# A change to a kernel

A Trainium2 kernel in Tile. Each change is traced through the code before it is run; then its result is given, and at the end why.

## The inputs

From the reference program:

~~~python
kernel_name = 'mk_pixart_seq_d1_seqx_r2_67aa4b'
~~~

The reference program's inputs, by name, type and shape:

~~~text
x: float32 [16, 1024, 512]
ctx_1024: float32 [16, 64, 512]
cond_1024: float32 [16, 512]
L0_xcond_Wq: float32 [512, 512]
L0_xcond_bq: float32 [512]
L0_xcond_Wkv: float32 [512, 1024]
L0_xcond_bkv: float32 [1024]
L0_xcond_Wp: float32 [512, 512]
L0_xcond_bp: float32 [512]
L0_xcond_Wss_q: float32 [512, 1024]
L0_xcond_bss_q: float32 [1024]
L0_xcond_Wss_kv: float32 [512, 1024]
L0_xcond_bss_kv: float32 [1024]
~~~

## The kernel

This version passes the check below. Parts that the changes do not touch are left out, as marked.

~~~python
import math
from contextlib import ExitStack
import concourse.bass as bass
import concourse.tile as tile
from concourse import mybir
from concourse._compat import with_exitstack
from concourse.masks import make_identity
F32 = mybir.dt.float32
AF = mybir.ActivationFunctionType
ALU = mybir.AluOpType
AX = mybir.AxisListType
PSUM = bass.MemoryType.PSUM
P = 128
EPS = 1e-5
@with_exitstack
def cross_attention_block(
    ctx: ExitStack,
    tc: tile.TileContext,
    x: bass.AP,
    context: bass.AP,
    cond: bass.AP,
    w_q: bass.AP,
    b_q: bass.AP,
    w_kv: bass.AP,
    b_kv: bass.AP,
    w_p: bass.AP,
    b_p: bass.AP,
    w_ss_q: bass.AP,
    b_ss_q: bass.AP,
    w_ss_kv: bass.AP,
    b_ss_kv: bass.AP,
    out: bass.AP,
):
    nc = tc.nc
    B, LQ, H = x.shape
    LKV = context.shape[1]
    NH = 16
    DH = H // NH
    NC = H // P
    HPC = P // DH
    TB = 512
    NT = TB // P
    BPB = LQ // TB
    NB = B * BPB
    NJ = TB // 32
    HK = LKV // 2
    SCALE = 1.0 / math.sqrt(DH)
    assert H == 512 and 2 * LKV == P and BPB == 2 and NC == 4 and HPC == 4 and B == 16
    const = ctx.enter_context(tc.tile_pool(name="const", bufs=1))
    xpool = ctx.enter_context(tc.tile_pool(name="xpool", bufs=2))
    hpool = ctx.enter_context(tc.tile_pool(name="hpool", bufs=1))
    qpool = ctx.enter_context(tc.tile_pool(name="qpool", bufs=2))
    big = ctx.enter_context(tc.tile_pool(name="big", bufs=1))
    rpool = ctx.enter_context(tc.tile_pool(name="rpool", bufs=1))
    opool = ctx.enter_context(tc.tile_pool(name="opool", bufs=1))
    kvpool = ctx.enter_context(tc.tile_pool(name="kvpool", bufs=1))
    wpool = ctx.enter_context(tc.tile_pool(name="wpool", bufs=1))
    dram = ctx.enter_context(tc.tile_pool(name="dram", bufs=2, space=bass.MemoryType.DRAM))
    small = ctx.enter_context(tc.tile_pool(name="small", bufs=3))
    ps_s = ctx.enter_context(tc.tile_pool(name="ps_s", bufs=2, space=PSUM))
    ps_m = ctx.enter_context(tc.tile_pool(name="ps_m", bufs=1, space=PSUM))
    ctx.enter_context(tc.manual_schedule())
    nc.scalar.preload_act_table_set("natural_log_exp_and_others")
    ring = [0, 1, 2, 3]
    def bank(name, k=None):
        if k is None:
            k = ring.pop(0)
            ring.append(k)
        return ps_m.tile([P, TB], F32, tag=f"mm{k}", name=name)
    early = opool.tile([P, NC, TB], F32, tag="ot", name="early").rearrange("p c n -> p (c n)")
    room = [0]
    def early_tile(p, n):
        room[0] += n
        return early[:p, room[0] - n : room[0]]
    c_sb = early_tile(B, H)
    nc.sync.dma_start(c_sb, cond)
    x_tiles, r_tiles = {}, {}
    def rows_of(a, i):
        b, s = divmod(i, BPB)
        return a[b, s * TB : (s + 1) * TB, :].rearrange("(t p) h -> p t h", p=P)
    GROUPS = {"A": 0, "B": 1}
    PER = B // len(GROUPS)
    def load_x(i):
        t = xpool.tile([P, NT, H], F32, tag="x", name=f"x_{i}")
        nc.sync.dma_start(t, context_rows(i) if i in GROUPS else rows_of(x, i))
        x_tiles[i] = t
    def context_rows(i):
        b = GROUPS[i] * PER
        rows = context[b : b + PER].rearrange("b k h -> (b k) h")
        return rows.rearrange("(t p) h -> p t h", p=P)
    def load_first(k):
        if k == 0:
            x_tiles["A"] = xpool.tile([P, NT, H], F32, tag="x", name="x_A")
        nc.sync.dma_start(x_tiles["A"][:, k, :], context_rows("A")[:, k, :])
    def load_residual(i):
        tag = "r" if i < NB - 1 else "x"
        r = xpool.tile([P, NT, H], F32, tag=tag, name=f"r_{i}")
        nc.sync.dma_start(r, rows_of(x, i))
        r_tiles[i] = r
    w_ss = {}
    SS_HOMES = {
        ("kv", 0): (big, "big0"),
        ("kv", 1): (big, "big1"),
        ("q", 0): (rpool, "spread"),
        ("q", 1): (qpool, "wq"),
    }
    def load_scale_shift(name, w, j):
        pool, tag = SS_HOMES[name, j]
        t = pool.tile([P, NC, H], F32, tag=tag, name=f"wss_{name}_{j}")
        half = H // 2
        if (name, j) == ("kv", 0):
            rows = w.rearrange("(c p) (h o) -> p c h o", p=P, h=2)
            for c in range(NC):
                nc.sync.dma_start(
                    t[:, c, :].rearrange("p (h o) -> p h o", h=2), rows[:, c, :, :half]
                )
        else:
            for h in range(2):
                at = h * H + j * half
                nc.sync.dma_start(
                    t[:, :, h * half : (h + 1) * half],
                    w[:, at : at + half].rearrange("(c p) o -> p c o", p=P),
                )
        w_ss[name, j] = t
    NBR = 6 * NC
    brow = [early_tile(2 * NC, P), early_tile(NBR - 2 * NC, P)]
    BIASES = (((b_ss_kv, 2 * NC),), ((b_ss_q, 2 * NC), (b_q, NC), (b_kv[0:H], NC)))
    def load_biases(k):
        at = 0
        for src, n in BIASES[k]:
            nc.sync.dma_start(brow[k][at : at + n, :], src.rearrange("(r f) -> r f", f=P))
            at += n
    w_k_sb = big.tile([P, NC, H], F32, tag="big3", name="w_k_sb")
    wv_sums = xpool.tile([P, 4, NC // 2, H // 2], F32, tag="r", name="wv_sums")
    w_v_sb = xpool.tile([P, NC, H], F32, tag="r", name="w_v_sb")
    def load_context_weights(j, m):
        t = (w_k_sb, w_v_sb)[j]
        half = H // 2
        at = j * H + m * half
        nc.sync.dma_start(
            t[:, :, m * half : (m + 1) * half],
            w_kv[:, at : at + half].rearrange("(c p) o -> p c o", p=P),
        )
    w_q_sb = const.tile([P, NC, H], F32, name="w_q_sb")
    def load_query_weights():
        nc.sync.dma_start(w_q_sb, w_q.rearrange("(c p) o -> p c o", p=P))
    b_v_sb = opool.tile([P, H], F32, tag="s1", name="b_v_sb")
    def load_value_bias():
        b = b_kv[H : 2 * H].rearrange("(o h) -> o h", o=1)
        nc.sync.dma_start(b_v_sb, b.to_broadcast([P, H]))
    b_p_sb = const.tile([P, H], F32, name="b_p_sb")
    w_p_sb = const.tile([P, NC, H], F32, name="w_p_sb")
    def load_projection_bias():
        nc.sync.dma_start(b_p_sb, b_p.rearrange("(o h) -> o h", o=1).to_broadcast([P, H]))
    def load_projection():
        nc.sync.dma_start(w_p_sb, w_p.rearrange("(c p) o -> p c o", p=P))
    load_first(0)
    load_first(1)
    load_scale_shift("kv", w_ss_kv, 0)
    ident = const.tile([P, P], F32, name="ident")
    make_identity(nc, ident)
    eps_sb = const.tile([P, 1], F32, name="eps_sb")
    nc.vector.memset(eps_sb, EPS)
    ln_half = const.tile([P, 1], F32, name="ln_half")
    nc.vector.memset(ln_half, -math.log(2.0))
    BW = 32
    WARM = 34
    silu_t = early_tile(P, NC * BW).rearrange("p (c b) -> p c b", c=NC)
    nc.vector.memset(silu_t, 0.0)
    pc = bank("pc", 0)
    for c in range(NC):
        nc.tensor.transpose(
            pc[:, c * B : (c + 1) * B], c_sb[:, c * P : (c + 1) * P], ident[:B, :B]
        )
    pcv = pc[:, : NC * B].rearrange("p (c b) -> p c b", c=NC)
    den = early_tile(P, NC * B).rearrange("p (c b) -> p c b", c=NC)
    nc.scalar.activation(den, pcv, AF.Exp, scale=-1.0)
    nc.vector.tensor_scalar_add(den, den, 1.0)
    nc.vector.reciprocal(den, den)
    nc.vector.tensor_tensor(silu_t[:, :, :B], pcv, den, ALU.mult)
    bias_t = const.tile([P, NBR], F32, name="bias_t")
    bq_t = bias_t[:, 4 * NC : 5 * NC]
    bk_t = bias_t[:, 5 * NC : 6 * NC]
    def biases(k):
        n = (2 * NC, 4 * NC)[k]
        pb = bank("pb", 1)
        nc.tensor.transpose(pb[:, :n], brow[k], ident[:n, :n])
        if k == 0:
            nc.vector.tensor_copy(bias_t[:, 2 * NC : 4 * NC], pb[:, :n])
        else:
            nc.vector.tensor_copy(bias_t[:, : 2 * NC], pb[:, : 2 * NC])
            nc.vector.tensor_copy(bias_t[:, 4 * NC :], pb[:, 2 * NC : n])
        at = 2 * NC if k == 0 else 0
        nc.vector.tensor_scalar_add(bias_t[:, at : at + NC], bias_t[:, at : at + NC], 1.0)
    ss, pss_tiles = {}, {}
    spares = {}
    def spare(name, half):
        if half == 0:
            spares[name] = ps_s.tile([P, 2, TB], F32, tag="s", name=name)
        return spares[name][:, half, :]
    def scale_shift_rows(name, h):
        if h == 0:
            pss_tiles[name] = [bank(f"ps{k}_kv", 2 + k) if name == "kv" else spare("ss_q", k) for k in range(2)]
        pss = pss_tiles[name][0]
        for c in range(NC):
            for p in range(NC):
                nc.tensor.matmul(
                    pss[32 * p : 32 * p + 32, h * P : (h + 1) * P],
                    lhsT=silu_t[:, c, :],
                    rhs=w_ss[name, h][:, c, p * P : (p + 1) * P],
                    start=(c == 0),
                    stop=(c == NC - 1),
                    skip_group_check=True,
                )
    ssr = {}
    def scale_shift_taken(name, h, n=1):
        ssr[name, h] = early_tile(P, n * P)
        nc.vector.tensor_copy(ssr[name, h], pss_tiles[name][0][:, h * P : (h + n) * P])
    def scale_shift(name, off, h, n=1):
        rows = ssr.pop((name, h))
        pst = pss_tiles[name][1]
        if h == 0:
            ss[name] = const.tile([P, 2 * NC, BW], F32, name=f"ss_{name}")
        for k in range(n):
            j = h + k
            nc.tensor.transpose(
                pst[:, j * P : (j + 1) * P], rows[:, k * P : (k + 1) * P], ident
            )
        for j in range(h, h + n):
            both_ = ss[name].rearrange("p (e j c) b -> p e j c b", e=2, j=2)[:, :, j]
            bias = bias_t[:, off : off + 2 * NC].rearrange("p (e j c) -> p e j c", e=2, j=2)
            nc.vector.tensor_tensor(
                both_,
                pst[:, j * P : (j + 1) * P].rearrange("p (e c b) -> p e c b", e=2, c=2),
                bias[:, :, j].unsqueeze(3).to_broadcast([P, 2, 2, BW]),
                ALU.add,
            )
    def row_stats(mv, r):
        bs = small.tile([P, 6], F32, tag="bs", name="bs")
        nc.vector.bn_stats(bs, r)
        nc.vector.bn_aggr(mv, bs)
    def rstd_of(mv, n, apart):
        rstd = small.tile([P, 2, NT], F32, tag="rstdq", name="rstdq")[:, :, :n]
        work = small.tile([P, 4, NT], F32, tag="workq", name="workq")[:, :, :n]
        half, w, ve, minus = (work[:, k, :] for k in range(4))
        mean, var = mv[:, :, 0], mv[:, :, 1]
        nc.scalar.activation(half, var, AF.Ln, bias=eps_sb)
        nc.scalar.activation(half, half, AF.Exp, scale=-0.5, bias=ln_half)
        if apart:
            nc.scalar.activation(w, half, AF.Square, scale=2.0)
            nc.scalar.activation(ve, var, AF.Identity, bias=eps_sb)
            nc.scalar.mul(minus, mean, -1.0)
            nc.gpsimd.tensor_tensor(w, ve, w, ALU.mult)
            nc.gpsimd.tensor_scalar(w, w, -1.0, 3.0, ALU.mult, ALU.add)
            nc.gpsimd.tensor_tensor(rstd[:, 0, :], w, half, ALU.mult)
            nc.gpsimd.tensor_tensor(rstd[:, 1, :], rstd[:, 0, :], minus, ALU.mult)
        else:
            tt = nc.vector.scalar_tensor_tensor
            tt(w, half, -4.0, half, ALU.mult, ALU.mult)
            tt(w, var, EPS, w, ALU.add, ALU.mult)
            tt(rstd[:, 0, :], w, 3.0, half, ALU.add, ALU.mult)
            tt(rstd[:, 1, :], rstd[:, 0, :], -1.0, mean, ALU.mult, ALU.mult)
        return rstd
    q_mv, q_rstd = {}, {}
    def q_stats(i, ts=range(NT)):
        if ts[0] == 0:
            q_mv[i] = small.tile([P, NT, 2], F32, tag="mvq", name=f"mvq_{i}")
        for t in ts:
            row_stats(q_mv[i][:, t, :], x_tiles[i][:, t, :])
    def q_scale(i):
        q_rstd[i] = rstd_of(q_mv.pop(i), NT, True)
    def first_scale(h):
        q_rstd["A", h] = rstd_of(q_mv["A"][:, 2 * h : 2 * h + 2, :], 2, False)
    def normalise(dst, src, rstd, j):
        nc.scalar.activation(
            dst, src, AF.Identity, bias=rstd[:, 1, j : j + 1], scale=rstd[:, 0, j : j + 1]
        )
    def hidden(i, ts):
        for t in ts:
            row = x_tiles[i][:, t, :]
            rstd, k = (q_rstd["A", t // 2], t % 2) if i == "A" else (q_rstd[i], t)
            if i == "A" and t % 2 == 0:
                nc.vector.tensor_scalar(
                    row, row, rstd[:, 0, k : k + 1], rstd[:, 1, k : k + 1], ALU.mult, ALU.add
                )
            else:
                normalise(row, row, rstd, k)
    def residual(i, ts=range(NT)):
        for t in ts:
            nc.gpsimd.tensor_add(r_tiles[i][:, t, :], r_tiles[i][:, t, :], b_p_sb)
    k_tiles, v_tiles = {}, {}
    xt_tiles, qt_tiles, ht_tiles = {}, {}, {}
    def turn(i, ts):
        if ts[0] == 0:
            ht_tiles[i] = hpool.tile([P, 4, NC, NT, 32], F32, tag="ht", name=f"ht_{i}")
        for t in ts:
            nc.vector.transpose(
                ht_tiles[i][:, :, :, t, :].rearrange("p k c b -> p c k b"),
                x_tiles[i][:, t, :].rearrange("p (c k b) -> p c k b", c=NC, k=4),
            )
        if ts[-1] == NT - 1:
            x_tiles.pop(i)
    def features_tile(i):
        if i in GROUPS:
            pool, tag = (big, "big0") if i == "A" else (qpool, "vb")
            t = pool.tile([P, NC, TB], F32, tag=tag, name=f"xk_{i}", bufs=1)
        else:
            t = qpool.tile([P, 4, NC, NT * 32], F32, tag="xt", name=f"xt_{i}")
        xt_tiles[i] = t
        return t
    def move(i, two=False):
        ht = ht_tiles.pop(i)
        xt = features_tile(i)
        for k in range(4):
            for g in range(4):
                (nc.gpsimd if two and g % 2 else nc.sync).dma_start(
                    xt[32 * k : 32 * k + 32, g],
                    ht[32 * g : 32 * g + 32, k].rearrange("p c t b -> p c (t b)"),
                )
    def turned_features(i, t):
        if t == 0:
            features_tile(i)
        if t < 2:
            spares[i, t] = ps_s.tile([P, 2, TB], F32, tag="s", name=f"pxk_{i}_{t}")
        turned[i, t] = spares[i, t % 2][:, t // 2, :]
        for c in range(NC):
            nc.tensor.transpose(
                turned[i, t][:, c * P : (c + 1) * P], x_tiles[i][:, t, c * P : (c + 1) * P], ident
            )
    turned = {}
    def modulated(i, k, n, eng):
        t = 2 * n if eng is nc.vector else 2 * n + 1
        for c in (2 * k, 2 * k + 1):
            for j in range(2):
                b = GROUPS[i] * PER + 2 * t + j
                at = c * P + j * LKV
                src = turned[i, t][:, at : at + LKV]
                dst = xt_tiles[i][:, c, t * P + j * LKV : t * P + (j + 1) * LKV]
                scale = ss["kv"][:, c, b : b + 1]
                shift = ss["kv"][:, NC + c, b : b + 1]
                if eng is nc.vector:
                    eng.tensor_scalar(dst, src, scale, shift, ALU.mult, ALU.add)
                else:
                    eng.activation(dst, src, AF.Identity, scale=scale, bias=shift)
    pxt = []
    def turned_products():
        features_tile(0)
        pxt.extend(spare(f"pxt_{c // 2}", c % 2) for c in range(NC))
        for t in range(NT):
            for c in range(NC):
                nc.tensor.transpose(
                    pxt[c][:, t * P : (t + 1) * P], x_tiles[0][:, t, c * P : (c + 1) * P], ident
                )
        x_tiles.pop(0)
    def turned_scaled(c):
        nc.scalar.activation(
            xt_tiles[0][:, :, c].rearrange("p g (t b) -> p t g b", t=NT),
            pxt[c].rearrange("p (t g b) -> p t g b", t=NT, g=4),
            AF.Identity,
            scale=ss["q"][:, c, 0:1],
            bias=ss["q"][:, NC + c, 0:1],
        )
    def scale_features(i, cs=range(NC)):
        xt, b = xt_tiles[i], i // BPB
        for c in cs:
            nc.scalar.activation(
                xt[:, :, c, :],
                xt[:, :, c, :],
                AF.Identity,
                scale=ss["q"][:, c, b : b + 1],
                bias=ss["q"][:, NC + c, b : b + 1],
            )
    HO, HT, HC = H // 2, TB // 2, NC // 2
    wsums, xsums = {}, {}
    def column_half(w, m, k):
        return w[:, k * HC : (k + 1) * HC, m * HO : (m + 1) * HO]
    def column_sums(name, w, tile_, steps=range(4), eng=nc.gpsimd):
        t = wsums[name] = tile_
        for k in steps:
            a, b, op = (
                (column_half(w, 1, 0), column_half(w, 1, 1), ALU.add),
                (t[:, 0], column_half(w, 0, 0), ALU.subtract),
                (column_half(w, 0, 0), column_half(w, 1, 0), ALU.subtract),
                (column_half(w, 0, 1), t[:, 1], ALU.subtract),
            )[k]
            eng.tensor_tensor(t[:, k], a, b, op)
    def feature_half(i, k, n):
        if i in GROUPS:
            return xt_tiles[i][:, k * HC : (k + 1) * HC, n * HT : (n + 1) * HT]
        return xt_tiles[i][:, 2 * n : 2 * n + 2, k * HC : (k + 1) * HC, :]
    def feature_sums(i, eng=nc.gpsimd, steps=range(4)):
        if i in GROUPS:
            if i not in xsums:
                pool, tag = (big, "big1") if i == "A" else (opool, "ot")
                xsums[i] = pool.tile([P, 4, HC, HT], F32, tag=tag, name=f"xk_sums_{i}")
        else:
            if "q" not in xsums:
                xsums["q"] = qpool.tile([P, 4, 2, HC, P], F32, tag="wq", name="xt_sums")
            xsums[i] = xsums["q"]
        t = xsums[i]
        b12 = feature_half(i, 0, 1)
        for k in steps:
            dst, a, b = (
                (t[:, 0], feature_half(i, 1, 1), b12),
                (b12, b12, feature_half(i, 0, 0)),
                (t[:, 1], feature_half(i, 1, 1), b12),
                (t[:, 2], feature_half(i, 1, 0), t[:, 1]),
            )[k]
            eng.tensor_tensor(dst, a, b, ALU.subtract)
    CONTEXT_BANKS = {
# ... lines 411 to 416 left out
    def operands(i, name, n):
        w, ws, t = {"q": w_q_sb, "k": w_k_sb, "v": w_v_sb}[name], wsums.get(name), xsums.get(i)
        return {
            1: lambda: (column_half(w, 0, 0), feature_half(i, 0, 0)),
            2: lambda: (column_half(w, 0, 1), feature_half(i, 1, 0)),
            3: lambda: (ws[:, 3], feature_half(i, 1, 1)),
            4: lambda: (column_half(w, 1, 1), t[:, 2]),
            5: lambda: (ws[:, 0], feature_half(i, 0, 1)),
            6: lambda: (ws[:, 1], t[:, 1]),
            7: lambda: (ws[:, 2], t[:, 0]),
        }[n]()
    def seven(i, name, n, banks):
# ... lines 429 to 431 left out
        if new:
            qa[name, k] = bank(f"p{name}_{i}_{n}", banks[k])
        acc_ = qa[name, k]
        for m in range(2):
            for c in range(HC):
# ... lines 437 to 441 left out
                else:
                    lhsT, rhs = a[:, c, m * P : (m + 1) * P], x[:, :, c, :]
                    out_ = out_.rearrange("p (g n) -> p g n", g=2)
                nc.tensor.matmul(
                    out_,
                    lhsT=lhsT,
# ... lines 448 to 452 left out
    def seed(i, name, banks):
        qa[name, 1] = bank(f"p{name}_{i}_2", banks[1])
        nc.scalar.copy(qa[name, 1], qa[name, 0])
    OUTS = {1: (0, 0, 0), 2: (1, 0, 0), 6: (0, 1, 0), 7: (1, 1, 1), 3: (0, 0, 1)}
    ADDS = {2: (1, 0, 0), 5: (0, 1, 1), 4: (1, 1, 0)}
    def query_product(i, n):
        seven(i, "q", n, (0, 1))
    def query_seed(i):
        seed(i, "q", (0, 1))
    def places(dst, name, h, k, o):
        pq = qa[name, k][:, o % 2 * HT : (o % 2 + 1) * HT]
        dst = dst[:, o, :].rearrange("p (t g b) -> p g t b", t=NT, g=4)
        return (
            pq.rearrange("p (g t b) -> p g t b", g=2, t=NT),
            dst[:, 2 * h : 2 * h + 2],
        )
    def query_out(i, n):
        k, m, h = OUTS[n]
        if n == 2:
            qt_tiles[i] = qpool.tile([P, NC, TB], F32, tag="qt", name=f"qt_{i}", bufs=1)
        for o in (2 * m, 2 * m + 1):
            src, dst = places(qt_tiles[i], "q", h, k, o)
            nc.scalar.activation(dst, src, AF.Identity, bias=bq_t[:, o : o + 1])
    def query_added(i, n):
        k, m, h = ADDS[n]
        for o in (2, 3):
            src, dst = places(qt_tiles[i], "q", h, k, o)
            nc.vector.tensor_tensor(dst, src, dst, ALU.add)
    K_all = {g: kvpool.tile([P, NC, TB], F32, tag=f"K{g}", name=f"K_{g}") for g in GROUPS}
    V_all = {g: kvpool.tile([P, PER, 2, P], F32, tag=f"V{g}", name=f"V_{g}") for g in GROUPS}
    for g, at in GROUPS.items():
        for bl in range(PER):
            k_tiles[at * PER + bl] = K_all[g][:, :, bl * LKV : (bl + 1) * LKV]
            v_tiles[at * PER + bl] = V_all[g][:, bl]
    def key_out(i, n):
        k, m, h = OUTS[n]
        for o in (2 * m, 2 * m + 1):
            src = qa["k", k][:, o % 2 * HT : (o % 2 + 1) * HT]
            dst = K_all[i][:, o, h * HT : (h + 1) * HT]
            nc.scalar.activation(dst, src, AF.Identity, bias=bk_t[:, o : o + 1])
    def key_added(i, n):
        k, m, h = ADDS[n]
        src = qa["k", k].rearrange("p (o n) -> p o n", o=2)
        dst = K_all[i][:, 2 * m : 2 * m + 2, h * HT : (h + 1) * HT]
        nc.vector.tensor_tensor(dst, src, dst, ALU.add)
    stages = {}
    def value_places(i, m, h, k):
        if i not in stages:
            stages[i] = wpool.tile([P, NT, H], F32, tag="WT", name=f"stage_{i}")
        dst = stages[i][:, 2 * h : 2 * h + 2, m * HO : (m + 1) * HO]
        return qa["v", k].rearrange("p (t f) -> p t f", t=2), dst
    def value_out(i, n):
        k, m, h = OUTS[n]
        src, dst = value_places(i, m, h, k)
        b = b_v_sb[:, m * HO : (m + 1) * HO]
        nc.vector.tensor_tensor(dst, src, b.unsqueeze(1).to_broadcast([P, 2, HO]), ALU.add)
    def value_added(i, n):
        k, m, h = ADDS[n]
        src, dst = value_places(i, m, h, k)
        nc.vector.tensor_tensor(dst, src, dst, ALU.add)
    def value_move(i, m):
        for c in (2 * m, 2 * m + 1):
            for j in range(2):
                for z in range(2):
                    at = j * LKV + z * HK
                    nc.sync.dma_start(
                        V_all[i][32 * c : 32 * c + 32, j::2, z, :],
                        stages[i][at : at + HK, :, c * P : (c + 1) * P],
                    )
    def context_product(i, name, n):
        seven(i, name, n, CONTEXT_BANKS[i, name])
    def context_out(i, name, n):
        if i != "A" and n == 1:
            seed(i, name, CONTEXT_BANKS[i, name])
        elif n in OUTS and (i, n) != ("A", 2):
            (key_out if name == "k" else value_out)(i, n)
        else:
            (key_added if name == "k" else value_added)(i, n)
    s_tiles, m_tiles = {}, {}
    s_banks = {}
    def score_products(i, z):
        kt, qt = k_tiles[i // BPB], qt_tiles[i]
        pss = [ps_s.tile([P, 2, TB], F32, tag="s", name=f"ps_{i}_{z}_{e}") for e in range(2)]
        for r in range(HPC):
            rows = slice(32 * r, 32 * r + 32)
            for c in range(NC):
                nc.tensor.matmul(
                    pss[r // 2][32 * c : 32 * c + 32, r % 2, :],
                    lhsT=kt[rows, c, z * HK : (z + 1) * HK],
                    rhs=qt[rows, c, :],
                    start=True,
                    stop=True,
                )
        if z == 0:
            m_tiles[i] = small.tile([P, 2, HPC, NJ], F32, tag="m2", name=f"m2_{i}")
        if i < NB - 1:
            pool, tag = big, f"big{i % 2 * 2 + z}"
        else:
            pool, tag = ((hpool, "ht"), (qpool, "xt"))[z]
        s_tiles[i, z] = pool.tile([P, HPC, TB], F32, tag=tag, name=f"s_{i}_{z}")
        s_banks[i, z] = pss
    def maximum(i, z, e):
        nc.vector.tensor_reduce(
            m_tiles[i][:, z, 2 * e : 2 * e + 2, :],
            s_banks[i, z][e].rearrange("p r (j a) -> p r j a", a=32),
            AX.X,
            ALU.max,
            apply_transpose=True,
        )
    def copied(i, z, e):
        nc.scalar.copy(s_tiles[i, z][:, 2 * e : 2 * e + 2, :], s_banks[i, z][e])
    def scores(i, z, crossed=False):
        score_products(i, z)
        maximum(i, z, 0)
        copied(i, z, 1 if crossed else 0)
        maximum(i, z, 1)
        copied(i, z, 0 if crossed else 1)
    def both(dst, src, op):
        nc.vector.tensor_reduce(dst, src.rearrange("p z r j -> p (r j) z"), AX.X, op)
    def spread(i, src, name, other=False):
        if other:
            t = qpool.tile([P, 4, NC, NT * 32], F32, tag="xt", name=name)
            t = t.rearrange("p g c n -> p (g c n)")
        else:
            t = rpool.tile([P, HPC * TB], F32, tag="spread", name=name)
        nc.vector.transpose(t, src.unsqueeze(2).to_broadcast([P, HPC * NJ, 32]))
        return t.rearrange("p (r q) -> p r q", r=HPC)
    mb_tiles = {}
    def maxima(i):
        m = small.tile([P, HPC * NJ], F32, tag="m", name=f"m_{i}")
        both(m, m_tiles.pop(i), ALU.max)
        mb_tiles[i] = spread(i, m, f"mb_{i}", other=i == NB - 1)
    def subtract(i, eng=nc.gpsimd, zs=(0, 1)):
        for z in zs:
            eng.tensor_tensor(s_tiles[i, z], s_tiles[i, z], mb_tiles[i], ALU.subtract)
    l_tiles = {}
    def weights(i, z):
        p = s_tiles[i, z]
        nc.scalar.activation(p, p, AF.Exp, scale=SCALE)
    def sums(i, z):
        if z == 0:
            l_tiles[i] = small.tile([P, 2, HPC, NJ], F32, tag="l2", name=f"l2_{i}", bufs=1)
        nc.vector.tensor_reduce(
            l_tiles[i][:, z],
            s_tiles[i, z].rearrange("p r (j a) -> p r j a", a=32),
            AX.X,
            ALU.add,
            apply_transpose=True,
        )
    vb_tiles = {}
    def inverse(i):
        v = small.tile([P, HPC * NJ], F32, tag="v", name=f"v_{i}")
        both(v, l_tiles.pop(i), ALU.add)
        nc.vector.reciprocal(v, v)
        vb_tiles[i] = spread(i, v, f"vb_{i}", other=i == NB - 1)
    def divide(i, eng=nc.gpsimd):
        vb = vb_tiles.pop(i)
        for z in range(2):
            eng.tensor_tensor(s_tiles[i, z], s_tiles[i, z], vb, ALU.mult)
    sum_tiles, lt_tiles, vt_rows = {}, {}, {}
    def total(i):
        pool, tag = (xpool, "x") if i == NB - 2 else (big, f"big{(i + 1) % 2 * 2}")
        t = pool.tile([P, HPC, TB], F32, tag=tag, name=f"sum_{i}")
        nc.gpsimd.tensor_tensor(t, s_tiles[i, 0], s_tiles[i, 1], ALU.add)
        sum_tiles[i] = t
    def row_total(i):
        lt_tiles[i] = small.tile([P, HPC, NJ], F32, tag="lt", name=f"lt_{i}")
        nc.vector.tensor_reduce(
            lt_tiles[i],
            sum_tiles.pop(i).rearrange("p r (j a) -> p r j a", a=32),
            AX.X,
            ALU.add,
            apply_transpose=True,
        )
    def halves_total(i):
        lt_tiles[i] = small.tile([P, HPC, NJ], F32, tag="lt", name=f"lt_{i}")
        both(lt_tiles[i].rearrange("p r j -> p (r j)"), l_tiles.pop(i), ALU.add)
    def inverse_rows(i):
        lt = lt_tiles.pop(i)
        nc.vector.reciprocal(lt, lt)
        v = small.tile([P, NC, NJ], F32, tag="vr", name=f"vr_{i}")
        d = dram.tile([NC, 32, HPC, NJ], F32, tag="lt", name=f"ltd_{i}")
        nc.sync.dma_start(d.rearrange("c a r j -> (c a) r j"), lt)
        for r in range(HPC):
            nc.sync.dma_start(v[32 * r : 32 * r + 32], d[:, :, r, :].rearrange("c a j -> a c j"))
        vt_rows[i] = v
    def spread_rows(i):
        v = vt_rows.pop(i).rearrange("p c j -> p (c j)")
        t = qpool.tile([P, NC, TB], F32, tag="vb", name=f"vb_{i}", bufs=1)
        nc.vector.transpose(
            t.rearrange("p c q -> p (c q)"), v.unsqueeze(2).to_broadcast([P, NC * NJ, 32])
        )
        vb_tiles[i] = t
    def divided(i):
        vb = vb_tiles.pop(i)
        pool, tag = (big, "big2") if i == NB - 2 else (opool, "ot")
        ot = pool.tile([P, NC, TB], F32, tag=tag, name=f"ot_{i}")
        ot_tiles[i] = ot
        po = po_tiles.pop(i)
        for e in range(len(po)):
            if len(po) == NC:
# ... lines 654 to 660 left out
    def mix(i, apart=True, ks=(None,) * NC):
        vt = v_tiles[i // BPB]
        if apart:
            pairs = [ps_s.tile([P, 2, TB], F32, tag="s", name=f"po_{i}_{e}") for e in range(2)]
# ... lines 665 to 681 left out
    def mixed(i, es=(0, 1)):
        if es[0] == 0:
            if i == NB - 2:
                ot = hpool.tile([P, 4, NC, NT, 32], F32, tag="ht", name=f"ot_{i}")
                ot_tiles[i] = ot.rearrange("p k c t b -> p k (c t b)")
            else:
                ot_tiles[i] = opool.tile([P, NC, TB], F32, tag="ot", name=f"ot_{i}")
        n = NC // len(po_tiles[i])
        for e in es:
            for c in range(2 * e, 2 * e + 2, n):
                dst = ot_tiles[i][:, c : c + n, :] if n > 1 else ot_tiles[i][:, c, :]
                nc.scalar.copy(dst, po_tiles[i][c // n])
# ... lines 694 to 707 left out
    def projected(i, t):
        r = r_tiles[i]
        nc.vector.tensor_add(r[:, t, :], pp_tiles.pop((i, t)), r[:, t, :])
        nc.sync.dma_start(rows_of(out, i)[:, t, :], r[:, t, :])
        if t == NT - 1:
            r_tiles.pop(i)
    wt = {}
    def half_weights(k, o):
        return w_p_sb[:, k * HC : (k + 1) * HC, o * HO : (o + 1) * HO]
    def weight_sums(k):
        tt = nc.gpsimd.tensor_tensor
        if k == 0:
            wt[0] = wpool.tile([P, 4, HC, HO], F32, tag="WT", name="WT")
        WT = wt[0]
# ... lines 722 to 730 left out
    b_diff = const.tile([P, HO], F32, name="b_diff")
    acc = {}
    def acc_bank(i, n):
        if n == 2 and i >= NB - 2:
            return 1 if i == NB - 2 else 3
        return (2 if n in (1, 6, 5, 3) else 3) - (2 if i == NB - 1 else 0)
    def biased(i, k):
        b = b_first if k == 2 else b_diff
        k = acc_bank(i, 1 if k == 2 else 7)
        acc[k] = bank(f"pp_{i}_{k}", k)
        b = b.unsqueeze(1).to_broadcast([P, 2, HO])
        nc.scalar.copy(acc[k].rearrange("p (t h) -> p t h", t=2), b)
    s1_tiles, s2_tiles, s4_tiles = {}, {}, {}
    def half_rows(i, m, k):
        return ot_tiles[i][:, k * HC : (k + 1) * HC, m * HT : (m + 1) * HT]
    def row_sums(i, n):
        tt = nc.gpsimd.tensor_tensor
        if n == 0:
            s1_tiles[i] = opool.tile([P, HC, HT], F32, tag="s1", name=f"s1_{i}")
            tt(s1_tiles[i], half_rows(i, 1, 0), half_rows(i, 0, 0), ALU.subtract)
            tt(half_rows(i, 1, 0), half_rows(i, 1, 1), half_rows(i, 1, 0), ALU.subtract)
        else:
            s2_tiles[i] = opool.tile([P, HC, HT], F32, tag="s2", name=f"s2_{i}")
            tt(s2_tiles[i], half_rows(i, 1, 1), s1_tiles[i], ALU.subtract)
            s4 = half_rows(i, 0, 1)
            if i == NB - 1:
                s4 = rpool.tile([P, HPC * TB], F32, tag="spread", name="s4")
# ... lines 758 to 760 left out
    def product(i, n):
        rows, cols = {
            1: (lambda: half_rows(i, 0, 0), lambda: half_weights(0, 0)),
            2: (lambda: half_rows(i, 0, 1), lambda: half_weights(1, 0)),
            3: (lambda: half_rows(i, 1, 1), lambda: wt[0][:, 3]),
            4: (lambda: s4_tiles.pop(i), lambda: half_weights(1, 1)),
            5: (lambda: s1_tiles.pop(i), lambda: wt[0][:, 0]),
            6: (lambda: s2_tiles.pop(i), lambda: wt[0][:, 1]),
            7: (lambda: half_rows(i, 1, 0), lambda: wt[0][:, 2]),
        }[n]
        rows, cols = rows(), cols()
        k = acc_bank(i, n)
        if n == 2:
            acc[k] = bank(f"pp_{i}_{n}", k)
        for t in range(2):
            for c in range(HC):
                nc.tensor.matmul(
                    acc[k][:, t * HO : (t + 1) * HO],
                    lhsT=rows[:, c, t * P : (t + 1) * P],
                    rhs=cols[:, c, :],
                    start=n == 2 and t == 0 and c == 0,
# ... lines 782 to 784 left out
    def added(i, n):
# ... lines 786 to 789 left out
        if i == NB - 1:
            for ts in ((0,), (1,)) if n == 3 else ((0, 1),):
                ts = slice(ts[0], ts[-1] + 1)
                nc.vector.tensor_add(r[:, ts, :], a[:, ts, :], r[:, ts, :])
                if n in (2, 3, 4, 5):
                    dst = rows_of(out, i)[:, 2 * m : 2 * m + 2, o * HO : (o + 1) * HO]
                    nc.sync.dma_start(dst[:, ts, :], r[:, ts, :])
            return
        nc.vector.tensor_add(r, a, r)
        if n in (3, 4):
            nc.sync.dma_start(
                rows_of(out, i)[:, 2 * m : 2 * m + 2, :], r_tiles[i][:, 2 * m : 2 * m + 2, :]
            )
    w_k_sums = big.tile([P, 4, HC, HO], F32, tag="big2", name="w_k_sums")
    w_q_sums = qpool.tile([P, 4, HC, HO], F32, tag="wq", name="w_q_sums")
    warm = bank("warm", 1)
    for _ in range(WARM):
        nc.tensor.transpose(warm[:, :P], ident, ident)
    idle = bank("idle", 0)
    def keep_busy(n):
        for _ in range(n):
            nc.tensor.transpose(idle[:, :P], ident, ident)
    q_stats("A", (0,))
    q_stats("A", (1,))
    load_first(2)
    first_scale(0)
    load_biases(0)
    hidden("A", (0,))
    load_first(3)
    load_scale_shift("kv", w_ss_kv, 1)
    scale_shift_rows("kv", 0)
    keep_busy(2)
    biases(0)
    hidden("A", (1,))
    q_stats("A", (2,))
    load_context_weights(0, 0)
    scale_shift_taken("kv", 0)
    load_biases(1)
    load_context_weights(1, 0)
    q_stats("A", (3,))
    turned_features("A", 0)
    turned_features("A", 1)
    load_context_weights(0, 1)
    load_context_weights(1, 1)
    keep_busy(3)
    scale_shift("kv", 2 * NC, 0)
    modulated("A", 0, 0, nc.vector)
    first_scale(1)
    keep_busy(4)
    scale_shift_rows("kv", 1)
    modulated("A", 0, 0, nc.scalar)
    hidden("A", (2,))
    scale_shift_taken("kv", 1)
    hidden("A", (3,))
    turned_features("A", 2)
    column_sums("k", w_k_sb, w_k_sums, (0,))
    turned_features("A", 3)
    column_sums("v", w_v_sb, wv_sums, (0,))
    modulated("A", 0, 1, nc.scalar)
    scale_shift("kv", 2 * NC, 1)
    modulated("A", 1, 0, nc.vector)
    modulated("A", 0, 1, nc.vector)
    modulated("A", 1, 0, nc.scalar)
    biases(1)
    context_product("A", "k", 1)
    modulated("A", 1, 1, nc.vector)
    modulated("A", 1, 1, nc.scalar)
    column_sums("k", w_k_sb, w_k_sums, (2,))
    feature_sums("A", nc.vector, (0,))
    context_out("A", "k", 1)
    load_x(0)
    context_product("A", "v", 2)
    context_product("A", "k", 2)
    context_out("A", "k", 2)
    context_product("A", "v", 1)
    feature_sums("A", nc.vector, (1,))
    feature_sums("A", nc.vector, (2,))
    load_scale_shift("q", w_ss_q, 0)
    context_product("A", "k", 7)
    load_value_bias()
    column_sums("k", w_k_sb, w_k_sums, (1,))
    load_scale_shift("q", w_ss_q, 1)
    q_stats(0, (0,))
    q_stats(0, (1,))
    context_product("A", "k", 6)
    q_stats(0, (2,))
    scale_shift_rows("q", 0)
    column_sums("v", w_v_sb, wv_sums, (1,))
    context_out("A", "v", 1)
    q_stats(0, (3,))
    context_product("A", "v", 6)
    feature_sums("A", nc.vector, (3,))
    context_out("A", "v", 2)
# ... lines 883 to 889 left out
    context_out("A", "k", 6)
    scale_shift_rows("q", 1)
    column_sums("k", w_k_sb, w_k_sums, (3,))
    context_product("A", "v", 7)
    hidden(0, (3,))
    hidden(0, (2,))
    hidden(0, (1,))
    scale_shift_taken("q", 0, 2)
    scale_shift("q", 0, 0, 2)
    context_product("A", "v", 5)
    column_sums("v", w_v_sb, wv_sums, (3,))
    q_stats("B", (0,))
# ... lines 902 to 908 left out
    context_out("A", "v", 7)
    context_product("A", "k", 5)
    column_sums("q", w_q_sb, w_q_sums, (0,))
    column_sums("q", w_q_sb, w_q_sums, (1,))
# ... lines 913 to 915 left out
    turned_scaled(0)
    context_product("A", "k", 4)
    context_out("A", "k", 4)
    q_scale("B")
# ... lines 920 to 1416 left out
_INS = [
# ... lines 1418 to 1431 left out
_OUTS = [((16, 1024, 512), "float32")]
def kernel(**inputs):
# ... lines 1434 to 1440 left out
    for name in _INS:
        a = _np.ascontiguousarray(inputs[name])
        arrays[f"in_{name}_dram"] = a
        args.append(nc.dram_tensor(f"in_{name}_dram", a.shape, _mybir.dt.from_np(a.dtype), kind="ExternalInput").ap())
    for i, (shape, dtype) in enumerate(_OUTS):
        dt = _mybir.dt.from_np(_np.dtype(dtype))
        args.append(nc.dram_tensor(f"out_{i}_dram", shape, dt, kind="ExternalOutput").ap())
# ... lines 1448 to 1452 left out
~~~

## The check

Each version is built for the chip and then run in the instruction-level simulator with its race detector on. The run must end, and the outputs must be finite and agree with the reference within bounds. A version can fail by a data race, a semaphore race, a deadlock, NaN or inf, wrong values, a read of memory that it has not written, or a refusal by the build. The simulator fills memory that was never written with NaN and refuses most reads of bytes that still belong to an earlier tile. Tile gives a tile its slot at its first write; tiles of one tag take their slots in the order in which the code first writes them, while other ready work may be reordered; a deadlock over slots is found when the kernel is built.

## Change 1, to the kernel above

~~~diff
--- before.py
+++ after.py
@@ -60,7 +60,6 @@
     ps_s = ctx.enter_context(tc.tile_pool(name="ps_s", bufs=2, space=PSUM))
     ps_m = ctx.enter_context(tc.tile_pool(name="ps_m", bufs=1, space=PSUM))
     ctx.enter_context(tc.manual_schedule())
-    nc.scalar.preload_act_table_set("natural_log_exp_and_others")
     ring = [0, 1, 2, 3]
     def bank(name, k=None):
         if k is None:
@@ -73,7 +72,8 @@
         room[0] += n
         return early[:p, room[0] - n : room[0]]
     c_sb = early_tile(B, H)
-    nc.sync.dma_start(c_sb, cond)
+    def load_condition():
+        nc.sync.dma_start(c_sb, cond)
     x_tiles, r_tiles = {}, {}
     def rows_of(a, i):
         b, s = divmod(i, BPB)
@@ -88,10 +88,10 @@
         b = GROUPS[i] * PER
         rows = context[b : b + PER].rearrange("b k h -> (b k) h")
         return rows.rearrange("(t p) h -> p t h", p=P)
-    def load_first(k):
+    def load_first(k, n=1, eng=nc.sync):
         if k == 0:
             x_tiles["A"] = xpool.tile([P, NT, H], F32, tag="x", name="x_A")
-        nc.sync.dma_start(x_tiles["A"][:, k, :], context_rows("A")[:, k, :])
+        eng.dma_start(x_tiles["A"][:, k : k + n, :], context_rows("A")[:, k : k + n, :])
     def load_residual(i):
         tag = "r" if i < NB - 1 else "x"
         r = xpool.tile([P, NT, H], F32, tag=tag, name=f"r_{i}")
@@ -104,24 +104,18 @@
         ("q", 0): (rpool, "spread"),
         ("q", 1): (qpool, "wq"),
     }
-    def load_scale_shift(name, w, j):
+    def load_scale_shift(name, w, j, hs=(0, 1)):
         pool, tag = SS_HOMES[name, j]
-        t = pool.tile([P, NC, H], F32, tag=tag, name=f"wss_{name}_{j}")
+        if hs[0] == 0:
+            w_ss[name, j] = pool.tile([P, NC, H], F32, tag=tag, name=f"wss_{name}_{j}")
+        t = w_ss[name, j]
         half = H // 2
-        if (name, j) == ("kv", 0):
-            rows = w.rearrange("(c p) (h o) -> p c h o", p=P, h=2)
-            for c in range(NC):
-                nc.sync.dma_start(
-                    t[:, c, :].rearrange("p (h o) -> p h o", h=2), rows[:, c, :, :half]
-                )
-        else:
-            for h in range(2):
-                at = h * H + j * half
-                nc.sync.dma_start(
-                    t[:, :, h * half : (h + 1) * half],
-                    w[:, at : at + half].rearrange("(c p) o -> p c o", p=P),
-                )
-        w_ss[name, j] = t
+        for h in hs:
+            at = h * H + j * half
+            nc.sync.dma_start(
+                t[:, :, h * half : (h + 1) * half],
+                w[:, at : at + half].rearrange("(c p) o -> p c o", p=P),
+            )
     NBR = 6 * NC
     brow = [early_tile(2 * NC, P), early_tile(NBR - 2 * NC, P)]
     BIASES = (((b_ss_kv, 2 * NC),), ((b_ss_q, 2 * NC), (b_q, NC), (b_kv[0:H], NC)))
@@ -133,13 +127,14 @@
     w_k_sb = big.tile([P, NC, H], F32, tag="big3", name="w_k_sb")
     wv_sums = xpool.tile([P, 4, NC // 2, H // 2], F32, tag="r", name="wv_sums")
     w_v_sb = xpool.tile([P, NC, H], F32, tag="r", name="w_v_sb")
-    def load_context_weights(j, m):
+    def load_context_weights(j, m, k=None):
         t = (w_k_sb, w_v_sb)[j]
         half = H // 2
         at = j * H + m * half
+        cs = slice(0, NC) if k is None else slice(2 * k, 2 * k + 2)
         nc.sync.dma_start(
-            t[:, :, m * half : (m + 1) * half],
-            w_kv[:, at : at + half].rearrange("(c p) o -> p c o", p=P),
+            t[:, cs, m * half : (m + 1) * half],
+            w_kv[:, at : at + half].rearrange("(c p) o -> p c o", p=P)[:, cs, :],
         )
     w_q_sb = const.tile([P, NC, H], F32, name="w_q_sb")
     def load_query_weights():
@@ -154,9 +149,10 @@
         nc.sync.dma_start(b_p_sb, b_p.rearrange("(o h) -> o h", o=1).to_broadcast([P, H]))
     def load_projection():
         nc.sync.dma_start(w_p_sb, w_p.rearrange("(c p) o -> p c o", p=P))
-    load_first(0)
+    load_first(0, 1, nc.scalar)
+    nc.scalar.preload_act_table_set("natural_log_exp_and_others")
     load_first(1)
-    load_scale_shift("kv", w_ss_kv, 0)
+    load_condition()
     ident = const.tile([P, P], F32, name="ident")
     make_identity(nc, ident)
     eps_sb = const.tile([P, 1], F32, name="eps_sb")
@@ -167,17 +163,19 @@
     WARM = 34
     silu_t = early_tile(P, NC * BW).rearrange("p (c b) -> p c b", c=NC)
     nc.vector.memset(silu_t, 0.0)
+    den = early_tile(P, NC * B).rearrange("p (c b) -> p c b", c=NC)
     pc = bank("pc", 0)
-    for c in range(NC):
-        nc.tensor.transpose(
-            pc[:, c * B : (c + 1) * B], c_sb[:, c * P : (c + 1) * P], ident[:B, :B]
-        )
     pcv = pc[:, : NC * B].rearrange("p (c b) -> p c b", c=NC)
-    den = early_tile(P, NC * B).rearrange("p (c b) -> p c b", c=NC)
-    nc.scalar.activation(den, pcv, AF.Exp, scale=-1.0)
-    nc.vector.tensor_scalar_add(den, den, 1.0)
-    nc.vector.reciprocal(den, den)
-    nc.vector.tensor_tensor(silu_t[:, :, :B], pcv, den, ALU.mult)
+    def condition_turned():
+        for c in range(NC):
+            nc.tensor.transpose(
+                pc[:, c * B : (c + 1) * B], c_sb[:, c * P : (c + 1) * P], ident[:B, :B]
+            )
+        nc.scalar.activation(den, pcv, AF.Exp, scale=-1.0)
+    def silu():
+        nc.vector.tensor_scalar_add(den, den, 1.0)
+        nc.vector.reciprocal(den, den)
+        nc.vector.tensor_tensor(silu_t[:, :, :B], pcv, den, ALU.mult)
     bias_t = const.tile([P, NBR], F32, name="bias_t")
     bq_t = bias_t[:, 4 * NC : 5 * NC]
     bk_t = bias_t[:, 5 * NC : 6 * NC]
@@ -803,55 +801,59 @@
     w_k_sums = big.tile([P, 4, HC, HO], F32, tag="big2", name="w_k_sums")
     w_q_sums = qpool.tile([P, 4, HC, HO], F32, tag="wq", name="w_q_sums")
     warm = bank("warm", 1)
-    for _ in range(WARM):
-        nc.tensor.transpose(warm[:, :P], ident, ident)
-    idle = bank("idle", 0)
-    def keep_busy(n):
+    def warm_up(n):
         for _ in range(n):
-            nc.tensor.transpose(idle[:, :P], ident, ident)
+            nc.tensor.transpose(warm[:, :P], ident, ident)
+    load_scale_shift("kv", w_ss_kv, 0, (0,))
+    load_scale_shift("kv", w_ss_kv, 0, (1,))
+    condition_turned()
+    warm_up(12)
     q_stats("A", (0,))
     q_stats("A", (1,))
-    load_first(2)
+    silu()
+    warm_up(12)
     first_scale(0)
+    load_context_weights(0, 0, 0)
     load_biases(0)
+    load_context_weights(1, 0, 0)
+    load_biases(1)
+    load_scale_shift("kv", w_ss_kv, 1, (0,))
+    load_scale_shift("kv", w_ss_kv, 1, (1,))
+    load_first(2, 2)
+    load_context_weights(0, 0, 1)
+    load_context_weights(1, 0, 1)
+    load_context_weights(0, 1)
+    load_context_weights(1, 1)
     hidden("A", (0,))
-    load_first(3)
-    load_scale_shift("kv", w_ss_kv, 1)
-    scale_shift_rows("kv", 0)
-    keep_busy(2)
-    biases(0)
     hidden("A", (1,))
-    q_stats("A", (2,))
-    load_context_weights(0, 0)
-    scale_shift_taken("kv", 0)
-    load_biases(1)
-    load_context_weights(1, 0)
-    q_stats("A", (3,))
     turned_features("A", 0)
     turned_features("A", 1)
-    load_context_weights(0, 1)
-    load_context_weights(1, 1)
-    keep_busy(3)
+    warm_up(6)
+    scale_shift_rows("kv", 0)
+    scale_shift_taken("kv", 0)
+    biases(0)
     scale_shift("kv", 2 * NC, 0)
     modulated("A", 0, 0, nc.vector)
+    modulated("A", 0, 0, nc.scalar)
+    context_product("A", "k", 1)
+    context_product("A", "v", 1)
+    biases(1)
+    q_stats("A", (2,))
+    q_stats("A", (3,))
     first_scale(1)
-    keep_busy(4)
     scale_shift_rows("kv", 1)
-    modulated("A", 0, 0, nc.scalar)
+    scale_shift_taken("kv", 1)
     hidden("A", (2,))
-    scale_shift_taken("kv", 1)
     hidden("A", (3,))
+    scale_shift("kv", 2 * NC, 1)
+    modulated("A", 1, 0, nc.vector)
+    modulated("A", 1, 0, nc.scalar)
     turned_features("A", 2)
+    turned_features("A", 3)
     column_sums("k", w_k_sb, w_k_sums, (0,))
-    turned_features("A", 3)
     column_sums("v", w_v_sb, wv_sums, (0,))
     modulated("A", 0, 1, nc.scalar)
-    scale_shift("kv", 2 * NC, 1)
-    modulated("A", 1, 0, nc.vector)
     modulated("A", 0, 1, nc.vector)
-    modulated("A", 1, 0, nc.scalar)
-    biases(1)
-    context_product("A", "k", 1)
     modulated("A", 1, 1, nc.vector)
     modulated("A", 1, 1, nc.scalar)
     column_sums("k", w_k_sb, w_k_sums, (2,))
@@ -861,7 +863,6 @@
     context_product("A", "v", 2)
     context_product("A", "k", 2)
     context_out("A", "k", 2)
-    context_product("A", "v", 1)
     feature_sums("A", nc.vector, (1,))
     feature_sums("A", nc.vector, (2,))
     load_scale_shift("q", w_ss_q, 0)
~~~

### Trace

1. The hunks, in order.
   - The table preload moves below the first load. `c_sb`'s load becomes `load_condition()`.
   - `load_first` gains `n` and `eng`; it touches `x_A`, tag "x".
   - `load_scale_shift` gains `hs` and loses its special case for ("kv", 0); it touches tags big0, big1, spread and wq.
   - `load_context_weights` gains `k`, which picks two of four row chunks of `w_k_sb` or `w_v_sb`.
   - The first loads are re-issued: `x_A` row 0 from the scalar queue, then row 1, then cond.
   - `den` is carved before the PSUM tile `pc` (tag mm0). The silu work is split into `condition_turned()` and `silu()`.
   - `idle` (mm0) and `keep_busy` go; `warm_up(n)` writes `warm` (mm1).
   - The opening sequence is reordered. `context_product("A", "k", 1)` and `context_product("A", "v", 1)` now stand before `biases(1)` and before `scale_shift_rows("kv", 1)`.
   - The later `context_product("A", "v", 1)` is removed.

2. Loads of `x_A`. `load_first(0, 1, nc.scalar)` writes row tile 0:1, `load_first(1)` writes 1:2, and `load_first(2, 2)` writes 2:4. Together these are all four row tiles. `q_stats("A", (2,))` and (3,) follow the last load. A DMA from the scalar queue is hardware-generated according to the Trainium skill's DMA page, and it neither casts nor accumulates, so the operand is legal. Every row is written before its first read.

3. Scale/shift weights. For ("kv", 0), h=0 takes DRAM columns 0:256 into t columns 0:256, and h=1 takes 512:768 into 256:512. The removed special case placed `rows[:, c, :, :half]` in the same places. For j=1 the columns are 256:512 and 768:1024. `hs[0] == 0` makes the tile on the (0,) call, and the (1,) call finds it in `w_ss`. The default `(0, 1)` still serves the "q" calls. This closes.

4. Context weights. `load_context_weights(0, 0, 0)` writes `w_k_sb[:, 0:2, 0:256]`, which is exactly `column_half(w, 0, 0)`, the operand of product 1. The (1, 0, 0) call does the same for v. The k=1 calls write chunks 2:4, and m=1 is loaded whole. `column_sums(..., (0,))` reads columns 256:512, loaded earlier in the code by (0, 1) and (1, 1). This closes.

5. Condition path. `condition_turned()` writes all 64 columns of `pc` and Exp writes `den`. `silu()` completes `silu_t[:, :, :B]` over its memset zeros. `scale_shift_rows("kv", 0)` comes later. The pieces of `early` carved before the opening sequence keep their sizes: 512, 128, 128, 128 and 64 elements, so their total does not grow. `pc` on mm0 has its last reader in `silu()`, ahead of any later mm0 tile.

6. Features for product 1. `feature_half("A", 0, 0)` is `xt[:, 0:2, 0:256]`. `modulated("A", 0, 0, nc.vector)` writes chunks 0 and 1 for t=0, and the scalar call writes them for t=1. Are their scale columns ready? With j=0, `scale_shift` fills (e, c) = (0, 0:2) and (1, 0:2), i.e. scale 0, 1 and shift 4, 5. Those are the columns read for c = 0, 1. Data for both early products exists.

7. PSUM room. `ps_s` holds two tiles of two banks each. `turned_features("A", 0)` and ("A", 1) take both, and they live until the t=2 and t=3 modulations. That is four banks, so four remain, one each for mm0 to mm3. `bank(...)` only draws from these.

8. Tiles live on those four when product v1 is reached.
   - `ps0_kv` is on mm2 and `ps1_kv` on mm3, made at `scale_shift_rows("kv", 0)`. `ps0_kv` is written again by `scale_shift_rows("kv", 1)` and read by `scale_shift_taken("kv", 1)`. `ps1_kv` is written and read again in `scale_shift("kv", 2 * NC, 1)`. All three calls now stand after v1.
   - mm1 was used by `warm` and by `pb` of `biases(0)`, both finished. `biases(1)`, after v1, makes another `pb` on mm1.
   - mm0 is free after `pc`.

9. Which banks do k1 and v1 take? The `CONTEXT_BANKS` lines are left out, as are some lines of `seven`. The question can be settled for every choice. Each product writes `qa[name, k] = bank(...)`, a [P, 512] fp32 tile that fills one bank, with different names for k and v. Their readers, `context_out("A", "k", 1)` and `context_out("A", "v", 1)`, come well after `scale_shift("kv", 2 * NC, 1)`. Both accumulators must therefore be held across `biases(1)` and the second kv half.

10. The cases.
    - An accumulator on mm2 needs `ps0_kv` released. That release needs `scale_shift_rows("kv", 1)`, which is later on the tensor queue than the product that waits.
    - On mm3 it needs `ps1_kv` released, which needs the transpose of `scale_shift(..., 1)`, also later on the tensor queue.
    - On mm1, the `pb` of `biases(1)` waits for the accumulator's last reader. For k that is at earliest `key_out`, which reads `bk_t`, written by `biases(1)` itself. For v, `value_out` is a vector instruction queued behind the copies of `biases(1)`.
    - Both on mm0: v1 waits for k1's release, whose reader `key_out` needs `biases(1)`, queued on the tensor engine behind v1.
    Only one of the two can have mm0 alone, so the other falls into one of these cycles.

11. Could reordering dissolve the cycle? On mm2 or mm3, the second kv half does not read v1, so moving it ahead of v1 would break the wait. The same holds for moving `biases(1)` behind the v path on mm1. The kernel enters `tc.manual_schedule()`, which points to the written order being kept per engine, and in the code before the change k1 followed both `scale_shift(..., 1)` and `biases(1)`. Some doubt about the scheduler's freedom remains.

12. Remaining places. `turned_features("A", 2)` and ("A", 3) write the second halves of the `ps_s` tiles, other banks than those the t=0 and t=1 modulations read. The xk_A tile on big0 is first written after `scale_shift_rows("kv", 0)` last reads `wss_kv_0`. The xk sums on big1 come after `scale_shift_rows("kv", 1)`. These close.

13. Weighing. The loads, slices and operands are sound. Four banks are asked to hold two kv tiles, a bias tile and two open accumulators, five lives at once, and in written order the wait closes on itself. The forecast is a slot deadlock found at build, with a pass only if the scheduler may move the tensor work past the blocked product.

Verdict before the run: it deadlocks (chance of passing: 17 in 100).

### Result

The version deadlocked.

~~~text
DeadlockException: Deadlock detected!
Tile pv_A_1_250 (needed by I-251, InstMatmult from kernel.py::443) is waiting for a slot of tag 'mm2' of pool 'ps_m' (bufs=1); all of that tag's slots are held by ps0_kv_211.
Tile x_B_417 (needed by I-418, InstDMACopy from kernel.py::85) is waiting for a slot of tag 'x' of pool 'xpool' (bufs=2); all of that tag's slots are held by x_0_334, x_A_103.
If the tiles on a line above must be live at the same time, raise bufs= for their tag or give some of them another tag.
  line 1449, in kernel: with _tile.TileContext(nc) as tc:
~~~

## Trying a fix

Step 10 found this in its mm2 case: pv_A_1_250 waits at I-251 for mm2, held by ps0_kv_211. x_B_417 waits behind it. pk_A_1 passed, so it sits on mm0 or mm1; v1 must follow the second kv half, and biases(1) should precede k1.

~~~diff
--- before.py
+++ after.py
@@ -836,7 +836,6 @@
     modulated("A", 0, 0, nc.vector)
     modulated("A", 0, 0, nc.scalar)
+    biases(1)
     context_product("A", "k", 1)
-    context_product("A", "v", 1)
-    biases(1)
     q_stats("A", (2,))
     q_stats("A", (3,))
@@ -847,4 +846,5 @@
     hidden("A", (3,))
     scale_shift("kv", 2 * NC, 1)
+    context_product("A", "v", 1)
     modulated("A", 1, 0, nc.vector)
     modulated("A", 1, 0, nc.scalar)
~~~

At its new place v1 waits only for the copy in scale_shift_taken("kv", 1), whose matmuls stand earlier on the tensor queue. With biases(1) first, pb leaves mm1 before k1, whichever of mm0 and mm1 k1 uses. Product k1 stays ahead of the second kv half. The left-out CONTEXT_BANKS and seven lines are the remaining risk: v1 now precedes v2, which should not matter if they use separate banks. Chance of passing: 85 in 100.

The patched version passed the check.

The pass confirms the v1 move as a cure; no chip ran it, and v1 gives up its lead over the second kv half. That half releases mm2 at `scale_shift_taken("kv", 1)`, so v1 could stand right after it. The `biases(1)` swap is needed only if k1 sits on mm1, which the left-out `CONTEXT_BANKS` would decide; it was not tested alone and may add unneeded order. "waits only" holds for the slot: v1's operands also need `modulated("A", 0, 0, ...)`.

## Why change 1 failed

A tile waits until a slot of its tag is free, and where the tag has one slot (`bufs=1`) and `tc.manual_schedule()` keeps the waiting engine's written order, a release that needs work written later on that engine does not come. The message shows the first half: `pv_A_1` waits for mm2, held by `ps0_kv`. The deadlock and the pass bear out the second: `ps0_kv` is last read by the copy in `scale_shift_taken("kv", 1)`, and the matmuls of `scale_shift_rows("kv", 1)` that the copy waits for stood behind v1 and did not overtake it. In the starting kernel v1 came after `scale_shift("kv", 2 * NC, 1)`, so the kv tiles had had their last use before v1 asked for a bank.

On a chip. The build stops while the instructions are being ordered, so no program exists and nothing reaches a chip.

The trace in hindsight. The forecast was right. Steps 8 to 10 decided it. Steps 9 and 10 worked without the left-out `CONTEXT_BANKS` and part of `seven`, and covered every bank instead; the message picks the mm2 case for v1. The failed build settles the doubt left in step 11: the scheduler did not move `scale_shift_rows("kv", 1)` past the blocked product. The bank of the k1 accumulator is still not printed, and the pass of the patched version does not fix it, because `biases(1)` was moved in the same patch. The trace did not foresee the message's `x_B` line.

To carry over. When an instruction is moved earlier in a manually scheduled kernel, list the tiles that hold the slots it needs at its new place. Check that a slot can come free without work written behind the moved instruction on its engine; the holder's last use may be on another engine and still wait for such work, as the vector copy did here. Check also that the release of the moved instruction's own tile does not need work that waits for its slot.
